# A change to a kernel

A Trainium2 kernel in Tile for eight cores. Each change is traced through the code before it is run; then its result is given, and at the end why.

## The inputs

From the reference program:

~~~python
kernel_name = 'mk_prb_d1_jaxref_r4_38bd3c'
_drawn_inputs = setup_float32
def setup_float32(seed: int=0):
    np.random.seed(seed)
    _w = jnp.asarray
    def _L0_attn_setup():
        import jax, jax.numpy as jnp
        import numpy as np
        K_FACTOR = 0.5
        key = jax.random.key(0)
        k1, k2, k3, k4 = jax.random.split(key, 4)
        B, S, H, I = (1, 512, 1024, 2752)
        x = jax.random.normal(k1, (B, S, H), dtype=jnp.float32)
        w_gate = jax.random.normal(k2, (I, H), dtype=jnp.float32) * 0.02
        w_up = jax.random.normal(k3, (I, H), dtype=jnp.float32) * 0.02
        w_down = jax.random.normal(k4, (H, I), dtype=jnp.float32) * 0.02
        return {'x': x, 'w_gate': w_gate, 'w_up': w_up, 'w_down': w_down}
    _L0_attn_in = _L0_attn_setup()
    def _L0_ffn_setup():
        import jax, jax.numpy as jnp
        import numpy as np
        HID, INT, LAT, NE, K = (1024, 2048, 512, 8, 2)
        LN_EPS = 1e-05
        def _layernorm(x, gamma, beta):
            mu = jnp.mean(x, axis=-1, keepdims=True)
            var = jnp.var(x, axis=-1, keepdims=True)
            return (x - mu) * jax.lax.rsqrt(var + LN_EPS) * gamma + beta
        key = jax.random.key(0)
        ks = jax.random.split(key, 8)
        s = lambda d: 1.0 / np.sqrt(d)
        return {'hidden_states': jax.random.normal(ks[0], (4, 512, HID), jnp.float32), 'gate_w': jax.random.normal(ks[1], (HID, NE), jnp.float32) * s(HID), 'up_w': jax.random.normal(ks[2], (HID, INT), jnp.float32) * s(HID), 'down_w': jax.random.normal(ks[3], (INT, HID), jnp.float32) * s(INT), 'fc1_w': jax.random.normal(ks[4], (HID, LAT), jnp.float32) * s(HID), 'fc2_w': jax.random.normal(ks[5], (LAT, HID), jnp.float32) * s(LAT), 'expert_w': jax.random.normal(ks[6], (LAT, LAT), jnp.float32), 'ln_gamma': jnp.ones((HID,), jnp.float32), 'ln_beta': jnp.zeros((HID,), jnp.float32)}
    _L0_ffn_in = _L0_ffn_setup()
    _d = {'L0_attn_x': _L0_attn_in['x'], 'L0_attn_w_gate': _L0_attn_in['w_gate'], 'L0_attn_w_up': _L0_attn_in['w_up'], 'L0_attn_w_down': _L0_attn_in['w_down'], 'L0_ffn_gate_w': _L0_ffn_in['gate_w'], 'L0_ffn_up_w': _L0_ffn_in['up_w'], 'L0_ffn_down_w': _L0_ffn_in['down_w'], 'L0_ffn_fc1_w': _L0_ffn_in['fc1_w'], 'L0_ffn_fc2_w': _L0_ffn_in['fc2_w'], 'L0_ffn_expert_w': _L0_ffn_in['expert_w'], 'L0_ffn_ln_gamma': _L0_ffn_in['ln_gamma'], 'L0_ffn_ln_beta': _L0_ffn_in['ln_beta']}
    _x0 = _d['L0_attn_x']
    _d['L0_attn_x'] = jax.random.normal(jax.random.fold_in(jax.random.key(0), 1), (4, 512, 1024), dtype=_x0.dtype)
    del _x0
    return _d
def setup_float32(seed=0):
    import zlib
    import numpy as np
    out = dict(_drawn_inputs(seed))
    spreads = {'L0_ffn_ln_gamma': (1.0, 0.2), 'L0_ffn_ln_beta': (0.0, 0.1)}
    factors = {}
    for name, (base, spread) in spreads.items():
        noise = np.random.default_rng([zlib.crc32(name.encode()), seed]).standard_normal(out[name].shape)
        drawn = base * np.exp(spread * noise) if base else spread * noise
        out[name] = jnp.asarray(drawn.astype(out[name].dtype))
    for name, factor in factors.items():
        out[name] = (out[name] * factor).astype(out[name].dtype)
    return out
def setup_inputs():
    return {k: jnp.asarray(v).astype(jnp.bfloat16) for k, v in setup_float32(0).items()}
~~~

## The kernel

This version passes the check below.

~~~python
from concourse import mybir
import concourse.bass as bass
from concourse.libnrt import PhysicalAddress, get_dma_mask_from_physical, logical_to_physical_core_id
AF = mybir.ActivationFunctionType
ALU = mybir.AluOpType
BF = mybir.dt.bfloat16
F32 = mybir.dt.float32
I16 = mybir.dt.int16
KB = 1024
I_DIM = 2752
NCH = 22
KEEP0 = 1376
FIRST, SECOND = 1, 0
PARTS = (
    (FIRST, 0, 512, 0),
    (FIRST, 512, 512, 1),
    (SECOND, 0, 256, 2),
    (SECOND, 256, 256, 3),
    (SECOND, 512, 256, 4),
    (SECOND, 768, 128, 5),
    (SECOND, 896, 128, 5),
)
STORES = (
    (FIRST, 0, 512),
    (FIRST, 512, 512),
    (SECOND, 0, 256),
    (SECOND, 256, 256),
    (SECOND, 512, 256),
    (SECOND, 768, 256),
)
NCHUNKS = [(0, 256), (256, 256), (512, 512), (1024, 512), (1536, 512), (2048, 512), (2560, 192)]
GP = [(0, 256), (256, 256), (512, 512), (1024, 512), (1536, 512), (2048, 512), (2560, 192)]
DP = [(0, 8), (8, 15), (15, 22)]
UP = [(0, 256), (256, 512), (768, 512), (1280, 512), (1792, 512), (2304, 448)]
NWARM = 41
GROUPS = [list(range(8))]
def input_shard_spec():
    a8 = ("core_a", "core_b", "hbm")
    return {
        "L0_attn_x": (("core_a", "core_b"), "hbm", None),
        "L0_attn_w_gate": (None, a8),
        "L0_attn_w_up": (None, a8),
        "L0_attn_w_down": (a8, None),
        "L0_ffn_fc1_w": (a8, None),
    }
def kernel(tc, ins, outs):
    nc = tc.nc
    x_d = ins["L0_attn_x"][0, :, :].rearrange("(t p) h -> p t h", p=128)
    with tc.sbuf_pool(name="arena", bufs=1) as ar, tc.sbuf_pool(name="small", bufs=1) as sm, tc.psum_pool(
        name="mm", bufs=8
    ) as pm, tc.manual_schedule():
        gT = ar.tile([128, 8, I_DIM + 8], BF, name="gT", offset=0)
        dT = ar.tile([128, 8, NCH, 128], BF, name="dT", offset=0)
        uT = ar.tile([128, 8, I_DIM], BF, name="uT", offset=44 * KB)
        fin = ar.tile([128, 2, 8, 1024], BF, name="fin", offset=44 * KB)
        y = ar.tile([128, 2, 1024], F32, name="y", offset=76 * KB)
        xb = ar.tile([128, 2, 1024], BF, name="xb", offset=84 * KB)
        upw = ar.tile([128, 8, 2048], BF, name="upw", offset=88 * KB)
        dnw = ar.tile([128, 16, 1024], BF, name="dnw", offset=88 * KB)
        fold = ar.tile([128, 8, 512], BF, name="fold", offset=56 * KB)
        fold_r = ar.tile([128, 512], BF, name="fold_r", offset=64 * KB)
        fc2 = ar.tile([128, 4, 1024], BF, name="fc2", offset=48 * KB)
        sfd = ar.tile([128, 2 * NCH + 5, 128], BF, name="sfd", offset=128 * KB)
        sT = sfd[:, 0 : 2 * NCH, :].rearrange("p (t c) f -> p t c f", t=2)
        f_T = sfd[:, 2 * NCH : 2 * NCH + 4, :]
        S0 = 128 * KB + 256 * (2 * NCH + 5)
        W5 = 5632
        AB = 2 * I_DIM
        s_f = ar.tile([128, NCH * 128 + 640], BF, name="s1", offset=S0 + W5)
        s_t = [ar.tile([128, NCH * 128], BF, name="s0", offset=S0), s_f]
        rl = ar.tile([128, 2, 512], BF, name="rl", offset=S0 + 1 * W5)
        S0 += 1280
        ab = [ar.tile([128, I_DIM], BF, name="ab%d" % t, offset=S0 + 2 * W5 + t * AB) for t in range(2)]
        pT = ar.tile([128, NCH, 256], BF, name="pT", offset=S0 + 2 * W5 + 2 * AB)
        junk = [ar.tile([128, I_DIM], BF, name="junk%d" % t, offset=S0 + 4 * W5 + (2 + t) * AB) for t in range(2)]
        gam = ar.tile([128, 1024], BF, name="gam", offset=124 * KB)
        bet = ar.tile([128, 1024], BF, name="bet", offset=126 * KB)
        g_T = ar.tile([128, I_DIM], BF, name="g_T", offset=S0 + 4 * W5 + 3 * AB)
        u_T = ar.tile([128, I_DIM], BF, name="u_T", offset=S0 + 4 * W5 + 4 * AB)
        d_T = ar.tile([128, NCH, 128], BF, name="d_T", offset=S0 + 4 * W5 + 4 * AB)
        R0 = S0 + 5 * W5 + 4 * AB
        xT = ar.tile([128, 8, 256], BF, name="xT", offset=R0)
        hT = ar.tile([128, 16, 256], BF, name="hT", offset=R0 + 4 * KB)
        exw = ar.tile([128, 4, 512], BF, name="exw", offset=R0 + 12 * KB)
        eo = ar.tile([128, 4, 256], BF, name="eo", offset=R0 + 12 * KB)
        x1 = ar.tile([128, 2, 1024], BF, name="x1", offset=120 * KB)
        xn = ar.tile([128, 2, 1024], BF, name="xn", offset=S0 + 2 * W5 + AB)
        idn = sm.tile([128, 128], BF, name="idn")
        ones = sm.tile([128, 128], BF, name="ones")
        G0 = S0 + 4 * W5 + 2 * AB
        diag = ar.tile([128, 128], BF, name="diag", offset=G0)
        thrB = [ar.tile([128, 128], BF, name="thrB%d" % t, offset=G0 + 256 * (t + 1)) for t in range(2)]
        mhalf = sm.tile([128, 1], F32, name="mhalf")
        st = sm.tile([128, 2, 2, 6], F32, name="st")
        mv = sm.tile([128, 2, 2], F32, name="mv")
        rstd = sm.tile([128, 2], F32, name="rstd")
        lg = sm.tile([128, 2, 8], F32, name="lg")
        t8 = sm.tile([128, 2, 8], F32, name="t8")
        rw = sm.tile([128, 2], F32, name="rw")
        cand = sm.tile([128, 1], F32, name="cand")
        cnt = sm.tile([128, 1], F32, name="cnt")
        okb = sm.tile([128, 1], F32, name="okb")
        eps = sm.tile([128, 1], F32, name="eps")
        nb = sm.tile([128, 1], F32, name="nb")
        asum = sm.tile([128, 1], F32, name="asum")
        q = sm.tile([128, 1], F32, name="q")
        scr = sm.tile([128, 16], BF, name="scr")
        thr = [sm.tile([128, 1], I16, name="thr%d" % t) for t in range(2)]
        def after(first, load):
            tc.add_manual_dep(
                load.ins,
                first.ins.name,
                mybir.DependencyInfo(mybir.DependencyClass.Sync, mybir.DependencyReason.DATA),
                reason="behind the exchange",
            )
        upw_d = ins["L0_ffn_up_w"][:, :].rearrange("(c p) f -> p c f", p=128)
        def upw_load(lo, n):
            return nc.sync.dma_start(out=upw[:, :, lo : lo + n], in_=upw_d[:, :, lo : lo + n])
        for t in range(2):
            for h in range(2):
                nc.sync.dma_start(out=x1[:, t, 512 * h : 512 * h + 512], in_=x_d[:, t, 512 * h : 512 * h + 512])
        upw_load(0, 256)
        upw_load(256, 256)
        upw_load(512, 512)
        nc.sync.dma_start_transpose(out=g_T[:, None, :], in_=ins["L0_attn_w_gate"][:, :])
        upw_load(1024, 256)
        upw_load(1280, 256)
        def mm_tile():
            return pm.tile([128, 512], F32, name="mmp")
        def tr_tile():
            return pm.tile([128, 8, 128], BF, name="mmp")
        nc.gpsimd.memset(ones[:], 1.0)
        nc.gpsimd.memset(idn[:], 0.0)
        nc.gpsimd.affine_select(
            out=idn[:], in_=idn[:], pattern=[[-1, 128]], compare_op=ALU.not_equal, fill=1.0, base=0, channel_multiplier=1
        )
        nc.gpsimd.memset(mhalf[:], -0.5)
        nc.gpsimd.memset(pT[0:64, 21, :], 0.0)
        nc.vector.memset(eps[:], 1e-5)
        nc.vector.memset(cand[:], 16384.0)
        nc.vector.memset(nb[:], 0.5 - 16384.0)
        def bn(src, t, c):
            nc.vector.bn_stats(out=st[:, t, c, :], in_=src[:, t, 512 * c : 512 * c + 512])
        def ln_scale(t, act=False):
            nc.vector.bn_aggr(out=mv[:, t, :], in_=st[:, t, :, :])
            r = rstd[:, t : t + 1]
            if act:
                nc.scalar.activation(out=r, in_=mv[:, t, 1:2], func=AF.Sqrt, bias=eps[:], scale=1.0)
                if t == 0:
                    bn(x1, 1, 0)
                nc.vector.reciprocal(r, r)
            else:
                nc.gpsimd.tensor_scalar(out=r, in0=mv[:, t, 1:2], scalar1=1e-5, scalar2=None, op0=ALU.add)
                nc.gpsimd.tensor_tensor(out=r, in0=r, in1=mhalf[:], op=ALU.pow)
        def ln_norm(dst, src, t, lo=0, hi=1024, op1=ALU.mult):
            nc.vector.tensor_scalar(
                out=dst[:, t, lo:hi],
                in0=src[:, t, lo:hi],
                scalar1=mv[:, t, 0:1],
                scalar2=rstd[:, t : t + 1],
                op0=ALU.subtract,
                op1=op1,
            )
        warm = mm_tile()
        for i in range(NWARM):
            nc.tensor.matmul(warm[:, 0:128], lhsT=ones[:], rhs=ones[:], start=(i == 0), stop=(i == NWARM - 1))
        def x_transpose(t, h):
            tp = tr_tile()
            for c in range(4):
                k = 128 * (4 * h + c)
                nc.tensor.transpose(tp[:, c, :], xn[:, t, k : k + 128], idn[:])
            ev = nc.vector.tensor_copy if h else nc.scalar.copy
            ev(out=xT[:, 4 * h : 4 * h + 4, 128 * t : 128 * t + 128], in_=tp[:, 0:4, :])
        bn(x1, 0, 0)
        bn(x1, 0, 1)
        ln_scale(0, True)
        ln_norm(xn, x1, 0, 0, 512)
        ln_norm(xn, x1, 0, 512, 1024)
        bn(x1, 1, 1)
        for h in range(2):
            x_transpose(0, h)
        ln_scale(1, True)
        ln_norm(xn, x1, 1, 0, 512)
        ln_norm(xn, x1, 1, 512, 1024)
        def gcast(cc, k, dst, src, o, n):
            inc = cc.remote_dma_broadcast_einops(
                dst[:, :, o : o + n], src[:, o : o + n], remote_sem=cc.sems[k], repeat="R p f -> S p R f"
            )
            cc.wait_inc(cc.sems[k], inc, acquire=[dst[:, :, o : o + n]])
        with tc.collective(replica_groups=GROUPS, shared_outs=[gT[:, :, 0:I_DIM]], sems=len(GP)) as cc:
            for i, (o, n) in enumerate(GP):
                gcast(cc, i, gT, g_T, o, n)
        g_in = nc.gpsimd.tensor_copy(out=scr[:, 0:11], in_=gT[:, 0, 0:I_DIM:256])
        def up_mm(ps, j, b, lo, n):
            i = 2 * j + b
            for c in range(8):
                nc.tensor.matmul(
                    ps[:, 256 * b + lo : 256 * b + lo + n],
                    lhsT=upw[:, c, 128 * i : 128 * i + 128],
                    rhs=xT[:, c, lo : lo + n],
                    start=(c == 0),
                    stop=(c == 7),
                )
        def up_out(ps, j):
            a = nc.scalar.activation(out=rl[:, j % 2, :], in_=ps[:], func=AF.Relu)
            nc.vector.tensor_tensor(
                out=hT[:, 2 * j : 2 * j + 2, :].rearrange("p a b -> p (a b)"), in0=ps[:], in1=rl[:, j % 2, :], op=ALU.mult
            )
            return a
        early = [mm_tile() for j in range(2)]
        for lo in range(0, 256, 128):
            for j in range(2):
                for b in range(2):
                    if (lo, j, b) == (0, 1, 1):
                        x_transpose(1, 0)
                        x_transpose(1, 1)
                    up_mm(early[j], j, b, lo, 128)
        for j in range(2):
            up_out(early[j], j)
        for j in range(2, 8):
            ps = mm_tile()
            for b in range(2):
                up_mm(ps, j, b, 0, 256)
            a = up_out(ps, j)
            if j == 2:
                after(a, upw_load(1536, 256))
                upw_load(1792, 256)
                nc.sync.dma_start(
                    out=gT[:, :, I_DIM : I_DIM + 8], in_=ins["L0_ffn_gate_w"][:, :].rearrange("(c p) f -> p c f", p=128)
                )
        def proj(t, w, o, n):
            ps = mm_tile()
            for c in range(8):
                nc.tensor.matmul(
                    ps[:, 0:n],
                    lhsT=xT[:, c, 128 * t : 128 * t + 128],
                    rhs=w[:, c, o : o + n],
                    start=(c == 0),
                    stop=(c == 7),
                )
            return ps
        def gate(t, k):
            o, n = NCHUNKS[k]
            ps = proj(t, gT, o, n if n > 192 else 200)
            if n == 192:
                nc.vector.tensor_copy(out=lg[:, t, :], in_=ps[:, 192:200])
            for lo, m, at in ((0, n, o),) if n > 192 else ((0, 128, o), (64, 128, o + 128)):
                a = nc.scalar.activation(out=s_t[t][:, at : at + m], in_=ps[:, lo : lo + m], func=AF.Silu)
            for at, m, to in ((o, n, o),) if n > 192 else ((o, 128, o), (o + 192, 64, o + 128)):
                nc.vector.tensor_scalar(
                    out=ab[t][:, to : to + m].bitcast(I16),
                    in0=s_t[t][:, at : at + m].bitcast(I16),
                    scalar1=0x7FFF,
                    scalar2=None,
                    op0=ALU.bitwise_and,
                )
            return a
        def d_search(t):
            bit = 16384
            while bit >= 1:
                nc.vector.tensor_scalar(
                    out=junk[0][:].bitcast(I16),
                    in0=ab[t][:].bitcast(I16),
                    scalar1=cand[:],
                    scalar2=None,
                    op0=ALU.is_lt,
                    op1=ALU.add,
                    accum_out=cnt[:],
                )
                nc.vector.tensor_scalar(
                    out=okb[:], in0=cnt[:], scalar1=float(KEEP0), scalar2=float(bit), op0=ALU.is_le, op1=ALU.mult
                )
                last = bit == 1
                nc.vector.scalar_tensor_tensor(
                    out=thr[t][:] if last else cand[:],
                    in0=okb[:],
                    scalar=-1.0 if last else -bit / 2.0,
                    in1=cand[:],
                    op0=ALU.add,
                    op1=ALU.add,
                )
                bit //= 2
                yield
        def a_search(t):
            bit = 16384
            while bit >= 1:
                nc.scalar.activation(
                    out=junk[1][:], in_=ab[t][:].bitcast(I16), func=AF.Sign, bias=nb[:], scale=1.0, accum_out=asum[:]
                )
                nc.scalar.activation(out=q[:], in_=asum[:], func=AF.Sign, bias=1.0, scale=1.0)
                if bit > 1:
                    nc.scalar.activation(out=nb[:], in_=q[:], func=AF.Identity, bias=nb[:], scale=-bit / 2.0)
                bit //= 2
                yield
        ds, as_ = d_search(FIRST), a_search(SECOND)
        def dstep(n=1):
            for _ in range(n):
                next(ds, None)
        def astep(n=1):
            for _ in range(n):
                next(as_, None)
        for k in range(3):
            sent = gate(SECOND, k)
            gate(FIRST, k)
        for k in range(3, 7):
            gate(SECOND, k)
        astep()
        gate(FIRST, 3)
        astep()
        gate(FIRST, 4)
        gate(FIRST, 5)
        gate(FIRST, 6)
        def after_u(load):
            after(u_in, load)
        dnw_d = ins["L0_ffn_down_w"][:, :].rearrange("(c p) f -> p c f", p=128)
        def dnw_load(i):
            return nc.sync.dma_start(out=dnw[:, 4 * i : 4 * i + 4, :], in_=dnw_d[:, 4 * i : 4 * i + 4, :])
        after(sent, dnw_load(0))
        after(g_in, nc.sync.dma_start_transpose(out=u_T[:, None, :], in_=ins["L0_attn_w_up"][:, :]))
        nc.sync.dma_start(out=exw[:], in_=ins["L0_ffn_expert_w"][:, :].rearrange("(c p) f -> p c f", p=128))
        nc.sync.dma_start(out=s_f[:, 2816:3328], in_=ins["L0_ffn_fc1_w"][:, :])
        nc.sync.dma_start(out=s_f[:, 3328:3456], in_=ins["L0_attn_w_down"][:, 2624:2752])
        with tc.collective(replica_groups=GROUPS, shared_outs=[uT[:]], sems=len(UP)) as cc:
            for i, (o, n) in enumerate(UP):
                gcast(cc, i, uT, u_T, o, n)
        u_in = nc.gpsimd.tensor_copy(out=scr[:, 0:6], in_=uT[:, 0, 200:I_DIM:500])
        for jj in range(11):
            ps = mm_tile()
            for b in range(2):
                i = 2 * jj + b
                col = 128 * i if i < 21 else I_DIM - 128
                for c in range(8):
                    nc.tensor.matmul(
                        ps[:, 256 * b : 256 * b + 256],
                        lhsT=uT[:, c, col : col + 128],
                        rhs=xT[:, c, :],
                        start=(c == 0),
                        stop=(c == 7),
                    )
            if jj < 10:
                ev = nc.scalar.copy(out=pT[:, 2 * jj : 2 * jj + 2, :].rearrange("p a b -> p (a b)"), in_=ps[:])
                if jj == 2:
                    after(ev, dnw_load(1))
                    after_u(nc.sync.dma_start_transpose(out=sfd[:, NCH:, :], in_=s_f[:]))
                    after_u(nc.sync.dma_start_transpose(out=d_T[:, 0:21, :], in_=ins["L0_attn_w_down"][:, 0:2688]))
                    after_u(nc.sync.dma_start_transpose(out=sT[:, SECOND, :, :], in_=s_t[SECOND][:]))
                    nc.gpsimd.tensor_copy(out=d_T[:, 21, :], in_=sfd[:, 2 * NCH + 4, :])
                    for i in range(2, 4):
                        dnw_load(i)
            else:
                nc.scalar.copy(out=pT[:, 20, :], in_=ps[:, 0:256])
                u_out = nc.scalar.copy(out=pT[64:128, 21, :], in_=ps[64:128, 256:512])
            if jj % 2:
                astep()
        ps = mm_tile()
        for k in range(4):
            nc.tensor.matmul(ps[:], lhsT=f_T[:, k, :], rhs=exw[:, k, :], start=(k == 0), stop=(k == 3))
        fold_out = nc.scalar.copy(out=fold_r[:], in_=ps[:])
        with tc.collective(replica_groups=GROUPS, shared_outs=[dT[:], fold[:]], sems=len(DP) + 1) as cc:
            inc = cc.remote_dma_broadcast_einops(
                fold[:], fold_r[:], remote_sem=cc.sems[len(DP)], repeat="R p f -> S p R f"
            )
            cc.wait_inc(cc.sems[len(DP)], inc, acquire=[fold[:]])
            def latent(src, w, dst, kk, j):
                ps = mm_tile()
                for b in range(2):
                    m = 2 * j + b
                    for c in range(kk):
                        nc.tensor.matmul(
                            ps[:, 256 * b : 256 * b + 256],
                            lhsT=w[:, c, 128 * m : 128 * m + 128],
                            rhs=src[:, c, :],
                            start=(c == 0),
                            stop=(c == kk - 1),
                        )
                nc.vector.tensor_copy(out=dst[:, 2 * j : 2 * j + 2, :].rearrange("p a b -> p (a b)"), in_=ps[:])
            for load in (
                nc.sync.dma_start(out=fc2[:], in_=ins["L0_ffn_fc2_w"][:, :].rearrange("(c p) f -> p c f", p=128)),
                nc.sync.dma_start(out=gam[:], in_=ins["L0_ffn_ln_gamma"][:].partition_broadcast(128)),
                nc.sync.dma_start(out=bet[:], in_=ins["L0_ffn_ln_beta"][:].partition_broadcast(128)),
            ):
                after(fold_out, load)
            astep()
            dstep(15)
            def on_diag(t):
                nc.vector.tensor_tensor(
                    out=diag[:], in0=idn[:], in1=thr[t][:].bitcast(BF).to_broadcast([128, 128]), op=ALU.mult
                )
            on_diag(FIRST)
            for t in range(2):
                nc.vector.max(out=t8[:, t, :], in_=lg[:, t, :])
                nc.vector.tensor_tensor(out=rw[:, t : t + 1], in0=t8[:, t, 0:1], in1=t8[:, t, 1:2], op=ALU.add)
            def ffn_down(pss, t, c0, c1):
                for c in range(c0, c1):
                    for hh in range(2):
                        m = nc.tensor.matmul(
                            pss[hh][:],
                            lhsT=hT[:, c, 128 * t : 128 * t + 128],
                            rhs=dnw[:, c, 512 * hh : 512 * hh + 512],
                            start=(c == 0),
                            stop=(c == 15),
                        )
                return m
            def shared_out(pss, t):
                ev = nc.scalar.copy if t == FIRST else nc.vector.tensor_copy
                for hh in range(2):
                    ev(out=y[:, t, 512 * hh : 512 * hh + 512], in_=pss[hh][:])
            def routed(t):
                for hh in range(2):
                    ps = mm_tile()
                    for c in range(4):
                        nc.tensor.matmul(
                            ps[:],
                            lhsT=eo[:, c, 128 * t : 128 * t + 128],
                            rhs=fc2[:, c, 512 * hh : 512 * hh + 512],
                            start=(c == 0),
                            stop=(c == 3),
                        )
                    sl = slice(512 * hh, 512 * hh + 512)
                    nc.vector.scalar_tensor_tensor(
                        out=y[:, t, sl], in0=ps[:], scalar=rw[:, t : t + 1], in1=y[:, t, sl], op0=ALU.mult, op1=ALU.add
                    )
            def signed(t):
                nc.vector.tensor_tensor(
                    out=pT[:, :, 128 * t : 128 * t + 128],
                    in0=pT[:, :, 128 * t : 128 * t + 128],
                    in1=sT[:, t, :, :],
                    op=ALU.mult,
                )
                sb = sT[:, t, :, :].bitcast(I16)
                nc.vector.tensor_scalar(out=sb, in0=sb, scalar1=0x7FFF, scalar2=None, op0=ALU.bitwise_and)
            def spread(t):
                ps = mm_tile()
                nc.tensor.matmul(ps[:, 0:128], lhsT=ones[:], rhs=diag[:], start=True, stop=True)
                return ps
            def mask(t, ps):
                nc.vector.tensor_copy(out=thrB[t][:], in_=ps[:, 0:128])
                for lo, hi in ((0, 6), (6, 14), (14, 22)):
                    m = sT[:, t, lo:hi, :]
                    p = pT[:, lo:hi, 128 * t : 128 * t + 128]
                    nc.vector.tensor_tensor(
                        out=m, in0=m, in1=thrB[t][:, None, :].to_broadcast([128, hi - lo, 128]), op=ALU.is_ge
                    )
                    nc.vector.tensor_tensor(out=p, in0=p, in1=m, op=ALU.mult)
            def ln_in(t):
                bn(y, t, 0)
                bn(y, t, 1)
                ln_scale(t)
            def ln_out(t):
                nc.gpsimd.tensor_tensor(out=y[:, t, :], in0=y[:, t, :], in1=gam[:], op=ALU.mult)
                nc.gpsimd.tensor_tensor(out=y[:, t, :], in0=y[:, t, :], in1=xb[:, t, :], op=ALU.add)
            def ln_all(t):
                for a, b, op0, op1 in (
                    (mv[:, t, 0:1], gam[:], ALU.subtract, ALU.mult),
                    (rstd[:, t : t + 1], xb[:, t, :], ALU.mult, ALU.add),
                ):
                    nc.vector.scalar_tensor_tensor(
                        out=y[:, t, :], in0=y[:, t, :], scalar=a, in1=b, op0=op0, op1=op1
                    )
            signed(FIRST)
            def d_piece(i, first):
                lo, hi = DP[i]
                inc = cc.remote_dma_broadcast_einops(
                    dT[:, :, lo:hi, :].rearrange("p r c f -> p r (c f)"),
                    d_T[:, lo:hi, :].rearrange("p c f -> p (c f)"),
                    remote_sem=cc.sems[i],
                    repeat="R p f -> S p R f",
                )
                after(first, cc.last_trigger)
                cc.wait_inc(cc.sems[i], inc, acquire=[dT[:, :, lo:hi, :]])
            astep(3)
            sh = [[mm_tile() for hh in range(2)] for t in range(2)]
            m = ffn_down(sh[FIRST], FIRST, 0, 8)
            d_piece(0, fold_out)
            ffn_down(sh[SECOND], SECOND, 0, 8)
            m = ffn_down(sh[FIRST], FIRST, 8, 16)
            for i in range(1, len(DP)):
                d_piece(i, fold_out)
            for t in range(2):
                nc.gpsimd.tensor_tensor(out=xb[:, t, :], in0=bet[:], in1=x1[:, t, :], op=ALU.add)
            tps = spread(FIRST)
            signed(SECOND)
            mask(FIRST, tps)
            shared_out(sh[FIRST], FIRST)
            ffn_down(sh[SECOND], SECOND, 8, 12)
            latent(xT, fold, eo, 8, 0)
            latent(xT, fold, eo, 8, 1)
            ffn_down(sh[SECOND], SECOND, 12, 16)
            shared_out(sh[SECOND], SECOND)
            astep(15)
        routed(FIRST)
        ln_in(FIRST)
        routed(SECOND)
        ln_norm(y, y, FIRST)
        ln_out(FIRST)
        ln_in(SECOND)
        nc.vector.scalar_tensor_tensor(
            out=thr[SECOND][:], in0=q[:], scalar=0.5, in1=nb[:], op0=ALU.mult, op1=ALU.subtract
        )
        on_diag(SECOND)
        o_d = outs[0].rearrange("a b h -> (a b) h").rearrange("(r t p) h -> p t r h", t=2, p=128)
        def down(parts):
            pss = [mm_tile() for i in parts]
            both = [(c, k) for c in range(12) for k in range(len(parts))]
            rest = [(c, k) for k in range(len(parts)) for c in range(12, NCH)]
            for c, k in both + rest:
                i, ps = parts[k], pss[k]
                if (i, c) == (0, 9):
                    tps = spread(SECOND)
                    mask(SECOND, tps)
                t, lo, n, _ = PARTS[i]
                nc.tensor.matmul(
                    ps[:, 0:n],
                    lhsT=pT[:, c, 128 * t : 128 * t + 128],
                    rhs=dT[:, lo // 128 : (lo + n) // 128, c, :],
                    start=(c == 0),
                    stop=(c == NCH - 1),
                )
            for i, ps in zip(parts, pss):
                t, lo, n, _ = PARTS[i]
                sl = slice(lo, lo + n)
                nc.vector.tensor_tensor(out=fin[:, t, 0, sl], in0=ps[:, 0:n], in1=y[:, t, sl], op=ALU.add)
        with tc.collective(replica_groups=GROUPS, shared_outs=[fin[:, :, 1:8, :]], sems=len(STORES)) as cc:
            down((0, 1))
            ln_all(SECOND)
            for i in range(2, len(PARTS)):
                down((i,))
            for arm in tc.SwitchCoreId([mybir.EngineType.Pool, mybir.EngineType.SP], n=512):
                rank = arm.logical % 8
                first = arm.logical - rank
                phys = [logical_to_physical_core_id(first + r, arm.node_id_4, trn_type="TRN2") for r in range(8)]
                masks = [get_dma_mask_from_physical(p, phys[0]) for p in phys]
                if rank == 0:
                    cc.wait_entry_barrier(synchronizes=[fin[:, :, 1:8, :]])
                to = PhysicalAddress.from_phys(phys[0])
                for k, (t, lo, n) in enumerate(STORES):
                    if rank == 0:
                        sl = slice(lo, lo + n)
                        sent = sum(1 for p in PARTS if p[3] == k)
                        cc.wait_inc(
                            cc.sems[k], sent * sum(m.bit_count() for m in masks[1:]), acquire=[fin[:, t, 1:8, sl]]
                        )
                        nc.sync.dma_start(out=o_d[:, t, :, sl], in_=fin[:, t, :, sl])
                for t, lo, n, k in PARTS:
                    if rank != 0:
                        sl = slice(lo, lo + n)
                        cc.remote_dma(
                            fin[:, t, rank, sl],
                            fin[:, t, 0, sl],
                            remote_sem=cc.sems[k],
                            pid=to.pnc,
                            routing_id=to.rid,
                            dma_engine_mask=masks[rank],
                        )
~~~

## The check

Each version is built for the chip and then run in the instruction-level simulator with its race detector on. The run must end, and the outputs must be finite and agree with the reference within bounds. A version can fail by a data race, a semaphore race, a deadlock, NaN or inf, wrong values, a read of memory that it has not written, or a refusal by the build. The simulator fills memory that was never written with NaN and refuses most reads of bytes that still belong to an earlier tile. Tile gives a tile its slot at its first write; tiles of one tag take their slots in the order in which the code first writes them, while other ready work may be reordered; a deadlock over slots is found when the kernel is built.

## Change 1, to the kernel above

~~~diff
--- before.py
+++ after.py
@@ -18,7 +18,8 @@
     (SECOND, 256, 256, 3),
     (SECOND, 512, 256, 4),
     (SECOND, 768, 128, 5),
-    (SECOND, 896, 128, 5),
+    (SECOND, 896, 64, 5),
+    (SECOND, 960, 64, 5),
 )
 STORES = (
     (FIRST, 0, 512),
@@ -31,7 +32,7 @@
 NCHUNKS = [(0, 256), (256, 256), (512, 512), (1024, 512), (1536, 512), (2048, 512), (2560, 192)]
 GP = [(0, 256), (256, 256), (512, 512), (1024, 512), (1536, 512), (2048, 512), (2560, 192)]
 DP = [(0, 8), (8, 15), (15, 22)]
-UP = [(0, 256), (256, 512), (768, 512), (1280, 512), (1792, 512), (2304, 448)]
+UP = [(2560, 192), (0, 256), (256, 512), (768, 512), (1280, 512), (1792, 512), (2304, 256)]
 NWARM = 41
 GROUPS = [list(range(8))]
 def input_shard_spec():
@@ -54,22 +55,24 @@
         uT = ar.tile([128, 8, I_DIM], BF, name="uT", offset=44 * KB)
         fin = ar.tile([128, 2, 8, 1024], BF, name="fin", offset=44 * KB)
         y = ar.tile([128, 2, 1024], F32, name="y", offset=76 * KB)
-        xb = ar.tile([128, 2, 1024], BF, name="xb", offset=84 * KB)
         upw = ar.tile([128, 8, 2048], BF, name="upw", offset=88 * KB)
-        dnw = ar.tile([128, 16, 1024], BF, name="dnw", offset=88 * KB)
+        dnw = [ar.tile([128, 4, 1024], BF, name="dnw%d" % i, offset=(88 + 8 * i) * KB) for i in range(4)]
         fold = ar.tile([128, 8, 512], BF, name="fold", offset=56 * KB)
         fold_r = ar.tile([128, 512], BF, name="fold_r", offset=64 * KB)
         fc2 = ar.tile([128, 4, 1024], BF, name="fc2", offset=48 * KB)
-        sfd = ar.tile([128, 2 * NCH + 5, 128], BF, name="sfd", offset=128 * KB)
-        sT = sfd[:, 0 : 2 * NCH, :].rearrange("p (t c) f -> p t c f", t=2)
-        f_T = sfd[:, 2 * NCH : 2 * NCH + 4, :]
-        S0 = 128 * KB + 256 * (2 * NCH + 5)
+        sfd = ar.tile([128, 2 * NCH + 7, 128], BF, name="sfd", offset=128 * KB)
+        SO = (0, NCH + 1)
+        sT = [sfd[:, o : o + NCH, :] for o in SO]
+        f_T = sfd[:, 2 * NCH + 1 : 2 * NCH + 5, :]
+        S0 = 128 * KB + 256 * (2 * NCH + 7)
         W5 = 5632
         AB = 2 * I_DIM
-        s_f = ar.tile([128, NCH * 128 + 640], BF, name="s1", offset=S0 + W5)
-        s_t = [ar.tile([128, NCH * 128], BF, name="s0", offset=S0), s_f]
-        rl = ar.tile([128, 2, 512], BF, name="rl", offset=S0 + 1 * W5)
-        S0 += 1280
+        s_s = ar.tile([128, NCH * 128 + 128], BF, name="s0", offset=S0)
+        s_f = ar.tile([128, NCH * 128 + 768], BF, name="s1", offset=S0 + W5 + 256)
+        s_t = [s_s, s_f]
+        u_x = [s_s[:, 2816:2944], s_f[:, 3456:3584]]
+        rl = ar.tile([128, 2, 512], BF, name="rl", offset=S0 + W5 + 256)
+        S0 += 256 + 1536
         ab = [ar.tile([128, I_DIM], BF, name="ab%d" % t, offset=S0 + 2 * W5 + t * AB) for t in range(2)]
         pT = ar.tile([128, NCH, 256], BF, name="pT", offset=S0 + 2 * W5 + 2 * AB)
         junk = [ar.tile([128, I_DIM], BF, name="junk%d" % t, offset=S0 + 4 * W5 + (2 + t) * AB) for t in range(2)]
@@ -81,8 +84,8 @@
         R0 = S0 + 5 * W5 + 4 * AB
         xT = ar.tile([128, 8, 256], BF, name="xT", offset=R0)
         hT = ar.tile([128, 16, 256], BF, name="hT", offset=R0 + 4 * KB)
-        exw = ar.tile([128, 4, 512], BF, name="exw", offset=R0 + 12 * KB)
-        eo = ar.tile([128, 4, 256], BF, name="eo", offset=R0 + 12 * KB)
+        exw = ar.tile([128, 4, 512], BF, name="exw", offset=116 * KB)
+        eo = ar.tile([128, 4, 256], BF, name="eo", offset=84 * KB)
         x1 = ar.tile([128, 2, 1024], BF, name="x1", offset=120 * KB)
         xn = ar.tile([128, 2, 1024], BF, name="xn", offset=S0 + 2 * W5 + AB)
         idn = sm.tile([128, 128], BF, name="idn")
@@ -314,42 +317,57 @@
             after(u_in, load)
         dnw_d = ins["L0_ffn_down_w"][:, :].rearrange("(c p) f -> p c f", p=128)
         def dnw_load(i):
-            return nc.sync.dma_start(out=dnw[:, 4 * i : 4 * i + 4, :], in_=dnw_d[:, 4 * i : 4 * i + 4, :])
+            return nc.sync.dma_start(out=dnw[i][:], in_=dnw_d[:, 4 * i : 4 * i + 4, :])
         after(sent, dnw_load(0))
         after(g_in, nc.sync.dma_start_transpose(out=u_T[:, None, :], in_=ins["L0_attn_w_up"][:, :]))
         nc.sync.dma_start(out=exw[:], in_=ins["L0_ffn_expert_w"][:, :].rearrange("(c p) f -> p c f", p=128))
         nc.sync.dma_start(out=s_f[:, 2816:3328], in_=ins["L0_ffn_fc1_w"][:, :])
         nc.sync.dma_start(out=s_f[:, 3328:3456], in_=ins["L0_attn_w_down"][:, 2624:2752])
+        for t in range(2):
+            nc.gpsimd.memset(u_x[t][:, 0:64], 0.0)
         with tc.collective(replica_groups=GROUPS, shared_outs=[uT[:]], sems=len(UP)) as cc:
             for i, (o, n) in enumerate(UP):
                 gcast(cc, i, uT, u_T, o, n)
         u_in = nc.gpsimd.tensor_copy(out=scr[:, 0:6], in_=uT[:, 0, 200:I_DIM:500])
-        for jj in range(11):
+        def u_rows(ps, i, at):
+            for c in range(8):
+                nc.tensor.matmul(
+                    ps[:, at : at + 256],
+                    lhsT=uT[:, c, 128 * i : 128 * i + 128],
+                    rhs=xT[:, c, :],
+                    start=(c == 0),
+                    stop=(c == 7),
+                )
+        for jj in range(-1, 10):
             ps = mm_tile()
-            for b in range(2):
-                i = 2 * jj + b
-                col = 128 * i if i < 21 else I_DIM - 128
-                for c in range(8):
-                    nc.tensor.matmul(
-                        ps[:, 256 * b : 256 * b + 256],
-                        lhsT=uT[:, c, col : col + 128],
-                        rhs=xT[:, c, :],
-                        start=(c == 0),
-                        stop=(c == 7),
-                    )
-            if jj < 10:
+            if jj < 0:
+                for t in range(2):
+                    for c in range(8):
+                        nc.tensor.matmul(
+                            ps[:, 256 + 64 * t : 320 + 64 * t],
+                            lhsT=xT[:, c, 128 * t : 128 * t + 128],
+                            rhs=uT[:, c, 2688:2752],
+                            start=(c == 0),
+                            stop=(c == 7),
+                        )
+                u_rows(ps, 20, 0)
+                for t in range(2):
+                    nc.scalar.copy(out=u_x[t][:, 64:128], in_=ps[:, 256 + 64 * t : 320 + 64 * t])
+                nc.scalar.copy(out=pT[:, 20, :], in_=ps[:, 0:256])
+            else:
+                u_rows(ps, 2 * jj, 0)
+                u_rows(ps, 2 * jj + 1, 256)
                 ev = nc.scalar.copy(out=pT[:, 2 * jj : 2 * jj + 2, :].rearrange("p a b -> p (a b)"), in_=ps[:])
                 if jj == 2:
                     after(ev, dnw_load(1))
-                    after_u(nc.sync.dma_start_transpose(out=sfd[:, NCH:, :], in_=s_f[:]))
+                    after_u(nc.sync.dma_start_transpose(out=sfd[:, NCH + 1 :, :], in_=s_f[:]))
                     after_u(nc.sync.dma_start_transpose(out=d_T[:, 0:21, :], in_=ins["L0_attn_w_down"][:, 0:2688]))
-                    after_u(nc.sync.dma_start_transpose(out=sT[:, SECOND, :, :], in_=s_t[SECOND][:]))
-                    nc.gpsimd.tensor_copy(out=d_T[:, 21, :], in_=sfd[:, 2 * NCH + 4, :])
+                    after_u(nc.sync.dma_start_transpose(out=sfd[:, 0 : NCH + 1, :], in_=s_s[:]))
+                    nc.gpsimd.tensor_copy(out=d_T[:, 21, :], in_=sfd[:, 2 * NCH + 5, :])
+                    for t, c in ((FIRST, 2 * NCH + 6), (SECOND, NCH)):
+                        nc.gpsimd.tensor_copy(out=pT[64:128, 21, 128 * t : 128 * t + 128], in_=sfd[64:128, c, :])
                     for i in range(2, 4):
                         dnw_load(i)
-            else:
-                nc.scalar.copy(out=pT[:, 20, :], in_=ps[:, 0:256])
-                u_out = nc.scalar.copy(out=pT[64:128, 21, :], in_=ps[64:128, 256:512])
             if jj % 2:
                 astep()
         ps = mm_tile()
@@ -396,7 +414,7 @@
                         m = nc.tensor.matmul(
                             pss[hh][:],
                             lhsT=hT[:, c, 128 * t : 128 * t + 128],
-                            rhs=dnw[:, c, 512 * hh : 512 * hh + 512],
+                            rhs=dnw[c // 4][:, c % 4, 512 * hh : 512 * hh + 512],
                             start=(c == 0),
                             stop=(c == 15),
                         )
@@ -424,10 +442,10 @@
                 nc.vector.tensor_tensor(
                     out=pT[:, :, 128 * t : 128 * t + 128],
                     in0=pT[:, :, 128 * t : 128 * t + 128],
-                    in1=sT[:, t, :, :],
+                    in1=sT[t],
                     op=ALU.mult,
                 )
-                sb = sT[:, t, :, :].bitcast(I16)
+                sb = sT[t].bitcast(I16)
                 nc.vector.tensor_scalar(out=sb, in0=sb, scalar1=0x7FFF, scalar2=None, op0=ALU.bitwise_and)
             def spread(t):
                 ps = mm_tile()
@@ -436,7 +454,7 @@
             def mask(t, ps):
                 nc.vector.tensor_copy(out=thrB[t][:], in_=ps[:, 0:128])
                 for lo, hi in ((0, 6), (6, 14), (14, 22)):
-                    m = sT[:, t, lo:hi, :]
+                    m = sT[t][:, lo:hi, :]
                     p = pT[:, lo:hi, 128 * t : 128 * t + 128]
                     nc.vector.tensor_tensor(
                         out=m, in0=m, in1=thrB[t][:, None, :].to_broadcast([128, hi - lo, 128]), op=ALU.is_ge
@@ -448,11 +466,11 @@
                 ln_scale(t)
             def ln_out(t):
                 nc.gpsimd.tensor_tensor(out=y[:, t, :], in0=y[:, t, :], in1=gam[:], op=ALU.mult)
-                nc.gpsimd.tensor_tensor(out=y[:, t, :], in0=y[:, t, :], in1=xb[:, t, :], op=ALU.add)
+                nc.gpsimd.tensor_tensor(out=y[:, t, :], in0=y[:, t, :], in1=x1[:, t, :], op=ALU.add)
             def ln_all(t):
                 for a, b, op0, op1 in (
                     (mv[:, t, 0:1], gam[:], ALU.subtract, ALU.mult),
-                    (rstd[:, t : t + 1], xb[:, t, :], ALU.mult, ALU.add),
+                    (rstd[:, t : t + 1], x1[:, t, :], ALU.mult, ALU.add),
                 ):
                     nc.vector.scalar_tensor_tensor(
                         out=y[:, t, :], in0=y[:, t, :], scalar=a, in1=b, op0=op0, op1=op1
@@ -477,7 +495,7 @@
             for i in range(1, len(DP)):
                 d_piece(i, fold_out)
             for t in range(2):
-                nc.gpsimd.tensor_tensor(out=xb[:, t, :], in0=bet[:], in1=x1[:, t, :], op=ALU.add)
+                nc.gpsimd.tensor_tensor(out=x1[:, t, :], in0=bet[:], in1=x1[:, t, :], op=ALU.add)
             tps = spread(FIRST)
             signed(SECOND)
             mask(FIRST, tps)
@@ -512,7 +530,7 @@
                 nc.tensor.matmul(
                     ps[:, 0:n],
                     lhsT=pT[:, c, 128 * t : 128 * t + 128],
-                    rhs=dT[:, lo // 128 : (lo + n) // 128, c, :],
+                    rhs=dT[:, lo // 128 : -(-(lo + n) // 128), c, lo % 128 : lo % 128 + min(n, 128)],
                     start=(c == 0),
                     stop=(c == NCH - 1),
                 )
~~~

### Trace

1. Hunks in order.
- PARTS: (SECOND, 896, 128, 5) becomes two 64-wide parts on semaphore 5.
- UP: 7 pieces, with (2560, 192) first and (2304, 256) last.
- Arena: `xb` removed; `dnw` becomes four tiles at 88, 96, 104 and 112 KB; `sfd` has 51 slots; `s_s` and `s_f` widen; `u_x` added; S0 shifts; `exw` moves to 116 KB and `eo` to 84 KB.
- Loads and u loop: `u_x` memsets, new trip jj = -1, wider transposes, Pool copies into `pT`.
- `ffn_down`, `signed`, `mask`: new indices.
- `ln_out`, `ln_all`, `bet` add: `x1` replaces `xb`.
- `down`: rhs slice of `dT`.

2. Arena in bytes. `sfd` is 51·256 = 13056 from 131072, ending at 144128. `s_s` takes 5888 to 150016. `s_f` starts at S0+5632+256 = 150016 and takes 7168 to 157184. S0 becomes 145920, so `ab0` starts at 157184 and `ab1` ends at 168192. `pT` ends at 179456, `junk0` at 184960, `junk1`/`g_T` at 190464, `u_T` at 195968 and `d_T` at 196096, which is R0. `xT` and `hT` end at 208384. The earlier end was 195072+16384 = 211456, so the arena shrinks and nothing collides at these seams.

3. Transpose shapes. `s_f` has 3584 columns, 28 blocks; `sfd[:, NCH + 1 :, :]` is slots 23..50, also 28. `s_s` has 2944 columns, 23 blocks, into slots 0..22. Slots 23..44 hold the FIRST gate, 45..48 fc1 (`f_T` is 45:49), 49 the tail of w_down (2·22+5) and 50 the FIRST `u_x`; slot 22 holds the SECOND `u_x`. `sT[0]` starts at 0 for SECOND = 0 and `sT[1]` at 23 for FIRST = 1. All indices agree.

4. Who writes `u_x`? Columns 0:64 come from `nc.gpsimd.memset(u_x[t][:, 0:64], 0.0)`, columns 64:128 from the scalar copies at jj = -1, both before the transposes in code and in the same tiles. Every input column of both transposes is written: gate reaches column 2816, fc1 3328, w_down 3456, `u_x` 3584.

5. Values of the tail. At jj = -1 lhsT is `xT[:, c, 128*t ...]` and rhs `uT[:, c, 2688:2752]`, giving 128 tokens by 64 features. After the transpose, partitions 64..127 hold features 2688..2751, copied to `pT[64:128, 21, 128*t...]`. The old line put column I_DIM-128+64 = 2688 on partition 64: the same. Partitions 0..63 keep the early zero memset. The Pool copy is SBUF to SBUF, so the ban on PSUM does not apply.

6. PSUM at jj = -1. One bank holds columns 256:320, 320:384 and 0:256. Could a later start spoil an earlier sum? The Trainium skill's PSUM page says a first matmul clears the written bits over the bank but not the data. Each group runs all 8 values of c before the next starts, so finished sums stay.

7. UP coverage: 192+256+4·512+256 = 2752. The first trip reads rows 2560..2752, piece 0. jj = 0 reads 0..255, piece 1; jj = 5 reads 1280..1535, piece 4; jj = 9 reads 2304..2559, the last piece. Each matmul reads ranges named in `acquire`, so none reads early.

8. The marker `u_in` samples columns 200, 700, 1200, 1700, 2200, 2700. The new last piece 2304..2559 has no sample, whereas the old (2304, 448) held 2700. Can a transpose then start while that piece is in flight? The Trainium skill's page on hangs warns of transposes beside remote writes. Tile serializes transposes against remote-DMA sends, and `gcast` puts every `cc.wait_inc` before `u_in` in code; whether Pool executes those waits is not printed. The marker is weakened. It makes no byte conflict: the transposes write `sfd` and `d_T`, and `d_T` takes its bytes only when `u_T` is released by all its accessors, the sends included.

9. `exw` at 116..120 KB lies over `upw` and over `dnw[3]` (112..120 KB). Its load follows the last `up_mm`, so the `upw` release precedes it. `dnw_load(0)` touches only 88..96 KB, which the split makes possible.

10. `dnw_load(3)` is written at jj == 2, yet `exw` is read after the loop by `rhs=exw[:, k, :]`. Is `exw` overwritten first, or is there a cycle? A release depends on all accessors of the tile, including that later matmul, so the first write of `dnw[3]` waits for it. The matmul needs `f_T`, whose transpose is ahead of `dnw_load(3)` on the sync queue, `exw`, already loaded, and a PSUM tile freed by scalar copies. The remaining u trips need only `uT` and `xT`. The next sync loads, fc2, gam and bet, wait on `fold_out` and are not needed by the fold matmul. `ffn_down` with c = 12..15 comes later on PE. No cycle follows, provided the schedule allows other engines past the waiting load; how strictly `manual_schedule` keeps the order across engines is not printed.

11. `eo` at 84..86 KB lies inside the old `uT` (44..87 KB) and beyond `y` (76..84 KB). Its first write is in `latent`, after all `uT` reads and after `fold`, which also took `uT` bytes. `fin` ends at 76 KB. No overlap is live.

12. `x1` in place: `out=x1, in0=bet, in1=x1` is elementwise over identical addresses. Its layernorm reads come earlier, and `ln_out` and `ln_all` come later under the same name. `x1` sits at 120..124 KB, `gam` at 124 KB and `dnw[3]` ends at 120 KB, so all are disjoint.

13. `dnw[c // 4][:, c % 4, ...]`: c = 0 is tile 0 row 0, c = 7 tile 1 row 3, c = 15 tile 3 row 3. This matches the loads of rows 4i..4i+3.

14. `down`: lo = 0, n = 512 gives blocks 0:4, columns 0:128. lo = 896, n = 64 gives 7:8 and 0:64; lo = 960 gives 7:8 and 64:128. Widths equal n. Semaphore 5 now expects `sent` = 3 parts, computed from PARTS, and the sending loop sends three, so the wait is exact and meets the last increment.

15. `astep` also runs at jj = -1, since -1 % 2 is 1. The generator yields 15 steps, and `next(as_, None)` absorbs the surplus calls, so the search still ends at bit 1. Values do not change.

16. Weighing. Indices, values, space and semaphore counts close. The unsampled last UP piece is a weakened marker, without a byte race in the printed lines. The riskiest access is `dnw_load(3)` over `exw`, closed by the release that waits for `rhs=exw[:, k, :]`, whose inputs do not depend on that load. If the order were strict across engines, a build deadlock would be the result. The forecast is a pass, with that residual.

Verdict before the run: it passes the check (chance of passing: 62 in 100).

### Result

The version passed the check.

## Why change 1 passed

A near version deadlocked:

~~~text
concourse.bass_interp.DeadlockException: Deadlock detected!
Tile rl_118 (needed by I-343, InstActivation from kernel.py::209) is waiting for a slot of tag 'offset=150016 bytes=2048 bufs=1 align_bytes=32' of pool 'arena' (bufs=1); live tiles on the bytes of that tag's free slots: s1_117.
If tiles on the same bytes must be live at the same time, give one of them other bytes, for example with offset= or a larger ring window.
Core 0, ins I-344, InstTensorTensor from kernel.py::210 deadlocked waiting for instruction I-343, InstActivation from kernel.py::209 to complete in instruction I-344
[cut]
~~~

From that version to this one (the hunks that bear on the fault; 5 others are left out):

~~~diff
--- before.py
+++ after.py
@@ -139,6 +140,4 @@
         nc.gpsimd.memset(mhalf[:], -0.5)
         nc.gpsimd.memset(pT[0:64, 21, :], 0.0)
-        for t in range(2):
-            nc.gpsimd.memset(u_x[t][:, 0:64], 0.0)
         nc.vector.memset(eps[:], 1e-5)
         nc.vector.memset(cand[:], 16384.0)
@@ -325,4 +324,6 @@
         nc.sync.dma_start(out=s_f[:, 2816:3328], in_=ins["L0_ffn_fc1_w"][:, :])
         nc.sync.dma_start(out=s_f[:, 3328:3456], in_=ins["L0_attn_w_down"][:, 2624:2752])
+        for t in range(2):
+            nc.gpsimd.memset(u_x[t][:, 0:64], 0.0)
         with tc.collective(replica_groups=GROUPS, shared_outs=[uT[:]], sems=len(UP)) as cc:
             for i, (o, n) in enumerate(UP):
~~~

The fragile place is the pair `rl` and `s_f`. `s_f` (tile `s1`) fills bytes 150016 to 157184, and `rl` takes 2048 bytes from 150016. A tile takes its bytes at its first write and gives them up only after its last accessor; that rule comes from the stated Tile behaviour, and the message fits it.

In the passing version `up_out` writes and reads `rl` for the last time at j = 7. Only then does `gate(FIRST, 0)` make the first write of `s_f`, and `nc.gpsimd.memset(u_x[t][:, 0:64], 0.0)` comes later still, after the gates.

The near version had that memset beside the early `pT` memset. Its t = 1 trip wrote `u_x[1]`, a slice of `s_f`, before any `up_out`. The message names the pair: `rl_118`, needed by I-343, waits on offset 150016 while `s1_117` is live. `s1` stays live until its later gate writes and its transpose. Those FIRST-gate activations follow `up_out`'s on ScalarE, so neither side can advance. I-344, the multiply reading `rl`, is stuck behind I-343. Moving the memset removes that early claim. Tile found this cycle without a program reaching a chip.

The trace in hindsight. The forecast was right. Steps 3, 5, 7, 13 and 14 recount correctly, and step 10 gave the main argument: `dnw_load(3)` waits for the `exw` read without a cycle. The build settles that one, which rested on unprinted `manual_schedule` behaviour.

The near fault was missed. Step 2 laid out `s_f` but omitted `rl` inside it; step 4 asked who writes `u_x`, not when that write claims `s1`.

Step 8's doubt whether Pool executes those waits has an answer: `cc.wait_inc` executes nothing by default, so `u_in` waits only for the pieces it samples. The Trainium skill warns of transposes beside remote writes; the passing version leaves piece 2304..2559 unsampled (not run on a chip).

To carry over. When a change adds an initialising write to a slice of a tile that shares bytes with another, find which write now comes first for the whole tile, and check that the other tile's last use precedes it.
